# A change to a kernel

A Trainium2 kernel in Tile for eight cores. Each change is traced through the code before it is run; then its result is given, and at the end why.

## The inputs

From the reference program:

~~~python
kernel_name = 'mk_adaln_ffn_d2_seqx_r4_cb9d26'
~~~

The reference program's inputs, by name, type and shape, before any split over the cores:

~~~text
x: bfloat16 [4, 512, 256]
cond_8: bfloat16 [4, 8]
L0_cond_weight: bfloat16 [8, 256, 256]
L0_cond_mask: bfloat16 [256, 256]
L0_cond_bias: bfloat16 [256]
L0_ffn_router_w: bfloat16 [8, 256]
L0_ffn_expert_weights: bfloat16 [8, 256, 256]
L1_cond_W_base: bfloat16 [256, 256]
L1_cond_b_base: bfloat16 [256]
L1_cond_As: bfloat16 [8, 16, 256]
L1_cond_Bs: bfloat16 [8, 256, 16]
L1_ffn_gate_w: bfloat16 [256, 8]
L1_ffn_exp_gate: bfloat16 [8, 256, 352]
L1_ffn_exp_up: bfloat16 [8, 256, 352]
L1_ffn_exp_down: bfloat16 [8, 352, 256]
L1_ffn_sh_gate: bfloat16 [2, 256, 352]
L1_ffn_sh_up: bfloat16 [2, 256, 352]
L1_ffn_sh_down: bfloat16 [2, 352, 256]
~~~

## The kernel

This version passes the check below.

~~~python
from contextlib import ExitStack
from concourse import bass, mybir
from concourse.libnrt import (
    PhysicalAddress,
    get_dma_mask_from_physical,
    logical_to_physical_core_id,
)
BF = mybir.dt.bfloat16
F32 = mybir.dt.float32
ACT = mybir.ActivationFunctionType
OP = mybir.AluOpType
AX = mybir.AxisListType
CORES = [list(range(8))]
T = 256
D = 256
E = 8
F = 352
SENDS = (((0, 128, 0, 256),), ((0, 128, 0, 128), (0, 128, 128, 80), (0, 48, 208, 48), (48, 80, 208, 48)))
STORES = (((0, 128, 1),), ((0, 48, 3), (48, 80, 4)))
FCH = ((0, 128), (128, 128), (256, 96))
SLOTS = 128
WIDE = (0, 128, F - 128)
def input_shard_spec():
    return {
        "x": (("core_a", "core_b"), "hbm", None),
        "L0_cond_weight": (None, ("core_a", "core_b", "hbm"), None),
        "L0_cond_mask": (("core_a", "core_b", "hbm"), None),
    }
def kernel(tc, ins, outs):
    nc = tc.nc
    out = outs[0]
    out_rows = out[:, :, :].flatten_outer_dims().rearrange("(r c p) d -> p r c d", r=8, p=128)
    PE, DVE, ACTE, SP = (mybir.EngineType.PE, mybir.EngineType.DVE, mybir.EngineType.Activation, mybir.EngineType.SP)
    POOL = mybir.EngineType.Pool
    with (
        tc.sbuf_pool(name="const", bufs=1) as cp,
        tc.sbuf_pool(name="wts", bufs=1) as wp,
        tc.sbuf_pool(name="work", bufs=1) as sb,
        tc.sbuf_pool(name="rot", bufs=6) as rot,
        tc.psum_pool(name="ps", bufs=7) as ps,
        tc.psum_pool(name="ps1", bufs=1) as ps1,
        tc.tile_pool(name="dram", bufs=1, space=bass.MemoryType.DRAM) as dp,
    ):
        with tc.manual_schedule(engines={PE, DVE, ACTE, SP, POOL}):
            fins, gath = _compute(tc, ins, cp, wp, sb, rot, ps, ps1, dp)
        with tc.collective(replica_groups=CORES, shared_outs=[b[:] for b in gath], sems=sum(len(x) for x in SENDS)) as cc:
            n = 0
            for c, sends in enumerate(SENDS):
                for arm in tc.SwitchCoreId([POOL, SP, ACTE], n=256):
                    rank = arm.logical % 8
                    if rank == 0 and c == 0:
                        cc.wait_entry_barrier(synchronizes=[b[:] for b in gath])
                    if rank == 0:
                        nc.scalar.dma_start(out=out_rows[:, 0, c], in_=fins[c][:])
                        done = 0
                        for k, (p0, pn, need) in enumerate(STORES[c]):
                            rows = slice(p0, p0 + pn)
                            for m in range(done, need):
                                q0, qn, d0, dn = sends[m]
                                cc.wait_inc(
                                    cc.sems[n + m], 7 * 8, acquire=[gath[c][q0 : q0 + qn, :, d0 : d0 + dn]]
                                )
                            done = need
                            (nc.scalar if k % 2 else nc.sync).dma_start(out=out_rows[rows, 1:8, c], in_=gath[c][rows])
                        continue
                    me = arm.pa.phys
                    dst = logical_to_physical_core_id(arm.logical - rank, arm.node_id_4)
                    mask_ = get_dma_mask_from_physical(me, dst)
                    engines = [e for e in range(16) if mask_ >> e & 1][:8]
                    pa = PhysicalAddress.from_phys(dst, node_id=arm.node_id_4)
                    for m, (p0, pn, d0, dn) in enumerate(sends):
                        cc.remote_dma(
                            gath[c][p0 : p0 + pn, rank - 1, d0 : d0 + dn],
                            fins[c][p0 : p0 + pn, d0 : d0 + dn],
                            remote_sem=cc.sems[n + m],
                            pid=pa.pnc,
                            routing_id=pa.rid,
                            dma_engine_mask=sum(1 << e for e in engines),
                        )
                n += len(sends)
def _compute(tc, ins, cp, wp, sb, rot, ps, ps1, dp):
    PE, DVE, ACTE = (mybir.EngineType.PE, mybir.EngineType.DVE, mybir.EngineType.Activation)
    nc = tc.nc
    v, a, t, g = nc.vector, nc.scalar, nc.tensor, nc.gpsimd
    warm = cp.tile([128, D], BF, name="warm")
    v.memset(warm[:], 1.0)
    ones = warm[:, 0:128]
    ident = cp.tile([128, 128], BF, name="ident")
    g.affine_select(
        out=ident[:], in_=ones, pattern=[[-1, 128]], compare_op=OP.is_equal, fill=0.0, base=0, channel_multiplier=1
    )
    rows = cp.tile([128, D], BF, name="rows")
    v.memset(rows[:], 0.0)
    g.dma_start(out=rows[E : E + 1], in_=ins["L0_cond_bias"].rearrange("(a p) -> a p", a=1))
    g.dma_start(out=rows[0:E], in_=ins["L0_ffn_router_w"][:, :])
    wball = [cp.tile([128, 8, 32], BF, name=f"wball{tt}") for tt in range(2)]
    exchange = ExitStack()
    cc = exchange.enter_context(tc.collective(replica_groups=CORES, shared_outs=[b[:] for b in wball], sems=2))
    yall = cp.tile([128, 4, E], BF, name="yall")
    nc.sync.dma_start(out=yall[:], in_=ins["cond_8"][:, :].unsqueeze(0).to_broadcast([128, 4, E]))
    wsl = cp.tile([128, 2, D], BF, name="wsl")
    a.dma_start(out=wsl[:], in_=ins["L0_cond_weight"].rearrange("e (o h) t -> (e o) h t", h=2))
    mask = cp.tile([32, D], BF, name="mask")
    nc.sync.dma_start(out=mask[:], in_=ins["L0_cond_mask"][:, :])
    xn = cp.tile([128, 2, D], BF, name="xn")
    a.dma_start(out=xn[:], in_=ins["x"][0].rearrange("(c p) d -> p c d", p=128))
    Bs = cp.tile([128, 2, E, 16], BF, name="Bs")
    we = wp.tile([128, 2, E, D], BF, name="we")
    def load_expert(h, c):
        nc.sync.dma_start(
            out=we[:, c, 2 * h : 2 * h + 2],
            in_=ins["L0_ffn_expert_weights"][2 * h : 2 * h + 2, c * 128 : c * 128 + 128, :].rearrange("e p o -> p e o"),
        )
    for h, c in ((0, 0), (1, 0), (2, 0), (0, 1)):
        load_expert(h, c)
    a.preload_act_table(ACT.Exp)
    idle = ps.tile([128, D], F32, name="big")
    def keep_warm(n):
        for _ in range(n):
            t.matmul(idle[:], lhsT=ones, rhs=warm[:], start=True, stop=True)
    keep_warm(11)
    by_row = ident[:].rearrange("p (e o) -> p o e", e=E)
    rsel = cp.tile([128, 16], F32, name="rsel")
    v.tensor_reduce(out=rsel[:], in_=by_row, axis=AX.X, op=OP.add)
    esel = cp.tile([128, E], F32, name="esel")
    v.tensor_reduce(out=esel[:], in_=ident[:].rearrange("p (e o) -> p e o", e=E), axis=AX.X, op=OP.add)
    ysel = cp.tile([128, 4, E], F32, name="ysel")
    v.tensor_tensor(out=ysel[:], in0=yall[:], in1=esel[:].unsqueeze(1).to_broadcast([128, 4, E]), op=OP.mult)
    ycol = cp.tile([128, 4], F32, name="ycol")
    v.tensor_reduce(out=ycol[:], in_=ysel[:], axis=AX.X, op=OP.add)
    yrep = cp.tile([128, 4, 16], BF, name="yrep")
    v.tensor_tensor(
        out=yrep[:], in0=rsel[:].unsqueeze(1).to_broadcast([128, 4, 16]),
        in1=ycol[:].unsqueeze(2).to_broadcast([128, 4, 16]), op=OP.mult,
    )
    pw = [ps.tile([128, 4, 16, 2], F32, name="big") for tt in range(2)]
    def weighted_rows(tt):
        for h in range(2):
            t.matmul(
                pw[tt][:, :, :, h], lhsT=wsl[:, h, tt * 128 : tt * 128 + 128], rhs=yrep[:], start=True, stop=True
            )
    tpm = ps1.tile([128, 2, 32], BF, name="tp")
    for tt in range(2):
        t.transpose(tpm[:, tt], mask[:, tt * 128 : tt * 128 + 128], ident[0:32, 0:32])
    maskT = cp.tile([128, 2, 32], BF, name="maskT")
    v.tensor_copy(maskT[:], tpm[:])
    weighted_rows(0)
    weighted_rows(1)
    keep_warm(1)
    send = [cp.tile([128, 4, 2, 32], BF, name=f"send{tt}") for tt in range(2)]
    for tt in range(2):
        v.tensor_tensor(
            out=send[tt][:],
            in0=pw[tt][:].rearrange("p b o h -> p b (o h)").unsqueeze(2).to_broadcast([128, 4, 2, 32]),
            in1=maskT[:, tt].unsqueeze(1).unsqueeze(1).to_broadcast([128, 4, 2, 32]),
            op=OP.mult,
        )
    a.copy(we[0:1, 1, 2, 0:1], send[0][0:1, 0, 0, 0:1])
    idx = cp.tile([128, 128, E], BF, name="idx")
    g.tensor_copy(idx[:], ident[:].unsqueeze(2).to_broadcast([128, 128, E]))
    w1 = cp.tile([128, 2, 128], BF, name="w1")
    g.memset(w1[:], 0.0)
    ybc = cp.tile([128, E], BF, name="ybc")
    pid = g.partition_id()
    g.dma_start(out=ybc[:], in_=ins["cond_8"][bass.ds(pid // 2, 1), :].to_broadcast([128, E]))
    for tt in range(2):
        inc = cc.remote_dma_broadcast_einops(
            wball[tt][:], send[tt][:].rearrange("p b k f -> p (b k) f"), remote_sem=cc.sems[tt],
            rearrange="R p S f -> S p R f",
        )
    for tt in range(2):
        cc.wait_inc(cc.sems[tt], inc, acquire=[wball[tt][:]])
    exchange.close()
    for h, c in ((1, 1), (2, 1), (3, 0), (3, 1)):
        load_expert(h, c)
    for o in range(2):
        nc.sync.dma_start(out=Bs[:, o], in_=ins["L1_cond_Bs"][:, o * 128 : o * 128 + 128, :].rearrange("e p r -> p e r"))
    wbase = cp.tile([128, 2, D], BF, name="wbase")
    nc.sync.dma_start(out=wbase[:], in_=ins["L1_cond_W_base"].rearrange("(c p) t -> p c t", p=128))
    As = cp.tile([128, D], BF, name="As")
    nc.sync.dma_start(out=As[:], in_=ins["L1_cond_As"].rearrange("e r c -> (e r) c"))
    sgu = [[wp.tile([128, 2, F], BF, name=f"sgu{k}{i}") for i in range(2)] for k in range(2)]
    rgu = [wp.tile([128, 2, E, F], BF, name=f"rgu{k}") for k in range(2)]
    for i in range(2):
        for k, key in enumerate(("gate", "up")):
            nc.sync.dma_start(out=sgu[k][i][:], in_=ins["L1_ffn_sh_" + key][i].rearrange("(c p) f -> p c f", p=128))
    for e in range(E):
        for k, key in enumerate(("gate", "up")):
            nc.sync.dma_start(
                out=rgu[k][:, :, e], in_=ins["L1_ffn_exp_" + key][e].rearrange("(c p) f -> p c f", p=128)
            )
    sdn = [wp.tile([128, 3, D], BF, name=f"sdn{i}") for i in range(2)]
    for i in range(2):
        src = ins["L1_ffn_sh_down"][i]
        nc.sync.dma_start(out=sdn[i][:, 0:2], in_=src[0:256].rearrange("(c p) d -> p c d", p=128))
        nc.sync.dma_start(out=sdn[i][0:96, 2], in_=src[256:F])
    rdn = wp.tile([128, E, 3, D], BF, name="rdn")
    w1d = dp.tile([2 * E, T], BF, name="w1d")
    wbc = sb.tile([128, 2 * E, T], BF, name="wbc")
    def load_down(e):
        nc.sync.dma_start(out=rdn[:, e, 0:2], in_=ins["L1_ffn_exp_down"][e, 0:256].rearrange("(c p) d -> p c d", p=128))
        nc.sync.dma_start(out=rdn[32:128, e, 2], in_=ins["L1_ffn_exp_down"][e, 256:F])
    for e in range(4):
        load_down(e)
    rows1 = cp.tile([128, D], BF, name="rows1")
    v.memset(rows1[:], 0.0)
    g.dma_start(out=rows1[0:1], in_=ins["L1_cond_b_base"].rearrange("(a p) -> a p", a=1))
    gw = cp.tile([128, 2, E], BF, name="gw")
    g.dma_start(out=gw[:], in_=ins["L1_ffn_gate_w"].rearrange("(c p) e -> p c e", p=128))
    rwT = sb.tile([128, 2, E], BF, name="rwT")
    b1T = sb.tile([128, 2, 1], BF, name="b1T")
    xT = sb.tile([128, 2, T], BF, name="xT")
    tpx = ps.tile([128, 2, T], BF, name="big")
    for d in range(2):
        for c in range(2):
            t.transpose(tpx[:, d, c * 128 : c * 128 + 128], xn[:, c, d * 128 : d * 128 + 128], ident[:])
    a.copy(xT[:], tpx[:])
    keep_warm(2)
    px = [ps.tile([128, 2, 128], F32, name="big") for c in range(2)]
    for c in range(2):
        for o in range(2):
            t.matmul(
                px[c][:, o], lhsT=xn[:, c, o * 128 : o * 128 + 128], rhs=ident[:], start=o == 0, stop=False,
                skip_group_check=True,
            )
    ph = [ps.tile([128, T], F32, name="big") for o in range(2)]
    for o in range(2):
        t.matmul(
            ph[o][:], lhsT=rows[:, o * 128 : o * 128 + 128], rhs=ident[:, E : E + 1].to_broadcast([128, T]),
            start=True, stop=False,
        )
    keep_warm(1)
    h0b = sb.tile([128, 2, T], BF, name="h0b")
    h0l = sb.tile([128, 2, T], BF, name="h0l")
    for tt in range(2):
        for o in range(2):
            t.matmul(
                ph[o][:], lhsT=wball[tt][:, 4 * o : 4 * o + 4].rearrange("p r f -> p (r f)"), rhs=xT[:, tt],
                start=False, stop=tt == 1,
            )
    tpr = ps1.tile([128, 2, 128], BF, name="tp")
    for o in range(2):
        t.transpose(tpr[:, o], rows[:, o * 128 : o * 128 + 128], ident[:])
    for o in range(2):
        a.copy(h0b[:, o], ph[o][:])
    a.copy(rwT[:], tpr[:, :, 0:E])
    for o in (0, 1):
        v.tensor_tensor(out=h0l[:, o], in0=ph[o][:], in1=h0b[:, o], op=OP.subtract)
    G0 = sb.tile([128, E, D], BF, name="G0")
    G1 = sb.tile([128, 4, D], BF, name="G1")
    dg1 = sb.tile([128, 128, 4], BF, name="dg1")
    pend = {}
    def expert_pair(c, e, halves=(0, 1)):
        if 0 in halves:
            pend[c, e] = ps.tile([128, 2, D], F32, name="big")
        pg = pend[c, e]
        for h in halves:
            t.matmul(pg[:], lhsT=h0b[:, h, c * 128 : c * 128 + 128], rhs=we[:, h, e : e + 2], start=h == 0, stop=h == 1)
    def expert_copy(c, e):
        a.copy(G0[:, e : e + 2], pend.pop((c, e))[:])
    m8 = sb.tile([128, 2, 8], F32, name="m80")
    yprod = sb.tile([128, E], F32, name="yprod")
    yown = sb.tile([128, 1], F32, name="yown")
    v.scalar_tensor_tensor(
        out=yprod[:], in0=ybc[:], scalar=1.0, in1=esel[:], op0=OP.mult, op1=OP.mult, accum_out=yown[:, 0:1]
    )
    dl = sb.tile([128, 2, 2, 8], F32, name="dl0")
    ex = sb.tile([128, 2, 2, 8], F32, name="ex0")
    mk0 = sb.tile([128, 2, E], F32, name="mk0")
    em = sb.tile([128, 2, E], F32, name="em0")
    s8 = sb.tile([128, 2, 1], F32, name="s80")
    r8 = sb.tile([128, 2, 1], F32, name="r80")
    s2 = sb.tile([128, 2, 1], F32, name="s20")
    den = sb.tile([128, 2, 1], F32, name="den0")
    rd = sb.tile([128, 2, 1], F32, name="rd0")
    w0 = sb.tile([128, 2, E], BF, name="w0")
    q = sb.tile([128, 2, E], F32, name="q0")
    rb = sb.tile([128, 2], F32, name="rb0")
    dg = sb.tile([128, 128, E], BF, name="dg0")
    dr = sb.tile([128, 2, 128], BF, name="dr0")
    h0s = sb.tile([128, E, 2, 128], BF, name="h0s")
    x1T = sb.tile([128, 2, T], BF, name="x1T")
    h1 = sb.tile([128, 2, T], BF, name="h1")
    chunk = [slice(c * 128, c * 128 + 128) for c in range(2)]
    wide = [128, 2, E]
    Asy = sb.tile([128, D], BF, name="Asy")
    g.tensor_scalar(out=Asy[:], in0=As[:], scalar1=yown[:, 0:1], scalar2=None, op0=OP.mult)
    gath = [wp.tile([128, 7, D], BF, name=f"gath{c}") for c in range(2)]
    for b in gath:
        g.memset(b[:], 0.0)
    g.memset(rdn[0:32, :, 2], 0.0)
    slot = cp.tile([128, 128, 4], BF, name="slot")
    g.iota(slot[:], pattern=[[1, 128], [0, 4]], base=1, channel_multiplier=0, allow_small_or_imprecise_dtypes=True)
    upto = cp.tile([128, 128], BF, name="upto")
    g.affine_select(
        out=upto[:], in_=ones, pattern=[[1, 128]], compare_op=OP.is_ge, fill=0.0, base=0, channel_multiplier=-1
    )
    half = cp.tile([128, 1], F32, name="half")
    g.iota(half[:], pattern=[[0, 1]], base=1, channel_multiplier=1, allow_small_or_imprecise_dtypes=True)
    g.tensor_scalar(out=half[:], in0=half[:], scalar1=0.5, scalar2=None, op0=OP.mult)
    extra = sb.tile([128, 2, D], F32, name="extra")
    g.memset(extra[:], 0.0)
    for e in (0, 2, 4):
        expert_pair(0, e, (0,))
    plg = ps1.tile([128, 2, E], F32, name="tp")
    for c in range(2):
        for n, (h_, o) in enumerate([(h0b, 0), (h0b, 1), (h0l, 0), (h0l, 1)]):
            t.matmul(plg[:, c], lhsT=h_[:, o, c * 128 : c * 128 + 128], rhs=rwT[:, o, 0:E], start=n == 0, stop=n == 3)
    expert_pair(0, 0, (1,))
    expert_pair(0, 2, (1,))
    expert_pair(0, 4, (1,))
    for c in range(2):
        v.max(out=m8[:, c], in_=plg[:, c])
    v.tensor_tensor(out=dl[:, :, 0], in0=plg[:], in1=m8[:, :, 0:1].to_broadcast(wide), op=OP.subtract)
    v.tensor_tensor(out=dl[:, :, 1], in0=m8[:], in1=m8[:, :, 0:1].to_broadcast(wide), op=OP.subtract)
    a.activation(ex[:, :, 0], dl[:, :, 0], ACT.Exp)
    a.activation(ex[:, :, 1], dl[:, :, 1], ACT.Exp)
    v.tensor_tensor(out=mk0[:], in0=plg[:], in1=m8[:, :, 1:2].to_broadcast(wide), op=OP.is_ge)
    expert_copy(0, 0)
    expert_copy(0, 2)
    v.tensor_tensor(out=em[:], in0=ex[:, :, 0], in1=mk0[:], op=OP.mult)
    v.tensor_reduce(out=s8[:], in_=ex[:, :, 0], axis=AX.X, op=OP.add)
    v.tensor_tensor(out=s2[:], in0=ex[:, :, 1, 0:1], in1=ex[:, :, 1, 1:2], op=OP.add)
    v.scalar_tensor_tensor(out=den[:], in0=s8[:], scalar=1e-6, in1=s2[:], op0=OP.mult, op1=OP.add)
    v.reciprocal(rd[:], den[:])
    v.tensor_tensor(out=w0[:], in0=em[:], in1=rd[:].to_broadcast(wide), op=OP.mult)
    for e in (0, 4):
        v.tensor_tensor(
            out=dg[:, :, e : e + 4], in0=idx[:, :, e : e + 4],
            in1=w0[:, 0, e : e + 4].unsqueeze(1).to_broadcast([128, 128, 4]), op=OP.mult,
        )
    v.tensor_tensor(
        out=dg1[:], in0=idx[:, :, 0:4], in1=w0[:, 1, 0:4].unsqueeze(1).to_broadcast([128, 128, 4]), op=OP.mult
    )
    v.reciprocal(r8[:], s8[:])
    for c in range(2):
        v.scalar_tensor_tensor(
            out=q[:, c], in0=w0[:, c], scalar=r8[:, c], in1=ex[:, c, 0], op0=OP.mult, op1=OP.mult,
            accum_out=rb[:, c : c + 1],
        )
    for c in range(2):
        v.tensor_scalar(out=dr[:, c], in0=ident[:], scalar1=rb[:, c : c + 1], scalar2=None, op0=OP.mult)
    expert_copy(0, 4)
    expert_pair(0, 6)
    expert_pair(1, 0)
    expert_pair(1, 2)
    pb = ps.tile([128, 4, 128], F32, name="big")
    for k in range(4):
        t.matmul(
            pb[:, k], lhsT=w0[:, 1, k + 4 : k + 5].to_broadcast([128, 128]), rhs=ident[:], start=True, stop=True
        )
    tpb = ps1.tile([128, 4, 128], BF, name="tp")
    for c in range(2):
        t.transpose(tpb[:, c], Bs[:, c].rearrange("p e r -> p (e r)"), ident[:])
    for o in range(2):
        t.transpose(tpb[:, 2 + o], rows1[:, o * 128 : o * 128 + 128], ident[:])
    expert_copy(0, 6)
    BsT = sb.tile([128, D], BF, name="BsT")
    a.activation(BsT[:], tpb[:, 0:2].rearrange("p c o -> p (c o)"), ACT.Copy, scale=2.0)
    a.copy(b1T[:], tpb[:, 2:4, 0:1])
    a.copy(G1[:, 0:2], pend.pop((1, 0))[:])
    a.copy(G1[:, 2:4], pend.pop((1, 2))[:])
    for k in range(4, E):
        v.tensor_tensor(
            out=h0s[:, k], in0=h0b[:, :, chunk[1]], in1=pb[:, k - 4].unsqueeze(1).to_broadcast([128, 2, 128]), op=OP.mult
        )
    def bias_and_out(c):
        for o in range(2):
            t.matmul(px[c][:, o], lhsT=ones, rhs=dr[:, c], start=False, stop=True, skip_group_check=True)
        a.copy(x1T[:, :, chunk[c]], px[c][:])
    def combine0(es):
        for e in es:
            for o in range(2):
                t.matmul(
                    px[0][:, o], lhsT=G0[:, e, chunk[o]], rhs=dg[:, :, e], start=False, stop=False,
                    skip_group_check=True,
                )
    def combine1(es):
        for e in es:
            for o in range(2):
                t.matmul(
                    px[1][:, o], lhsT=G1[:, e, chunk[o]], rhs=dg1[:, :, e], start=False, stop=False,
                    skip_group_check=True,
                )
    def scaled1(e):
        for o in range(2):
            for h in range(2):
                t.matmul(
                    px[1][:, o], lhsT=we[:, h, e, chunk[o]], rhs=h0s[:, e, h], start=False, stop=False,
                    skip_group_check=True,
                )
    def condition(c):
        p1 = ps.tile([128, 2, 128], F32, name="big")
        for o in range(2):
            for k in range(2):
                t.matmul(p1[:, o], lhsT=w1T[:, k, chunk[o]], rhs=x1T[:, k, chunk[c]], start=k == 0, stop=k == 1)
        v.tensor_tensor(
            out=h1[:, :, chunk[c]], in0=p1[:], in1=b1T[:].to_broadcast([128, 2, 128]), op=OP.add
        )
    combine0(range(4))
    pwb = ps.tile([128, 2, D], F32, name="big")
    for c in range(2):
        for o in range(2):
            t.matmul(
                pwb[:, c, o * 128 : o * 128 + 128],
                lhsT=wbase[:, o, c * 128 : c * 128 + 128],
                rhs=ident[:],
                start=c == 0 and o == 0,
                stop=False,
                skip_group_check=True,
            )
    for c in range(2):
        t.matmul(
            pwb[:, c], lhsT=Asy[:, c * 128 : c * 128 + 128], rhs=BsT[:], start=False, stop=True, skip_group_check=True
        )
    w1T = sb.tile([128, 2, D], BF, name="w1T")
    a.copy(w1T[:], pwb[:])
    combine0(range(4, E))
    bias_and_out(0)
    combine1(range(4))
    scaled1(4)
    a.preload_act_table(ACT.Silu)
    condition(0)
    for e in range(5, E):
        scaled1(e)
    bias_and_out(1)
    plg = ps1.tile([128, 4, E], F32, name="tp")
    shared = [[ps.tile([128, 2, T], F32, name="big") for f in range(3)] for i in range(2)]
    def logits(c):
        for o in range(2):
            t.matmul(plg[:, c], lhsT=h1[:, o, chunk[c]], rhs=gw[:, o], start=o == 0, stop=o == 1)
    def shared_gate_up(i, c, chunks=(0, 1, 2)):
        for f in chunks:
            f0, fn = FCH[f]
            for k, w_ in enumerate((sgu[0][i], sgu[1][i])):
                for d in range(2):
                    t.matmul(
                        shared[i][f][0:fn, k, chunk[c]],
                        lhsT=w_[:, d, f0 : f0 + fn],
                        rhs=h1[:, d, chunk[c]],
                        start=d == 0,
                        stop=d == 1,
                    )
    sact = [sb.tile([128, 3, T], BF, name=f"sact{i}") for i in range(2)]
    def finish_shared(i, f):
        fn = FCH[f][1]
        s = rot.tile([128, T], BF, name="s")
        a.activation(s[0:fn], shared[i][f][0:fn, 0], ACT.Silu)
        v.tensor_tensor(out=sact[i][0:fn, f], in0=s[0:fn], in1=shared[i][f][0:fn, 1], op=OP.mult)
    logits(0)
    shared_gate_up(0, 0)
    condition(1)
    shared_gate_up(1, 0)
    logits(1)
    h1t = sb.tile([128, 2, D], BF, name="h1t")
    tph = ps.tile([128, 2, D], BF, name="big")
    for c in range(2):
        for d in range(2):
            t.transpose(tph[:, c, chunk[d]], h1[:, d, chunk[c]], ident[:])
    m81 = sb.tile([128, 2, 8], F32, name="m81")
    for c in range(2):
        v.max(out=m81[:, c], in_=plg[:, c])
    mk = sb.tile([128, 2, E], BF, name="mk1")
    v.tensor_tensor(out=mk[:], in0=plg[:, 0:2], in1=m81[:, :, 1:2].to_broadcast([128, 2, E]), op=OP.is_ge)
    a.copy(h1t[:], tph[:])
    sm = sb.tile([128, 2, 1], F32, name="sm1")
    v.tensor_tensor(out=sm[:], in0=m81[:, :, 0:1], in1=m81[:, :, 1:2], op=OP.add)
    u1 = sb.tile([128, 2, E], F32, name="u1")
    v.scalar_tensor_tensor(
        out=u1[:], in0=plg[:, 0:2], scalar=2.0, in1=sm[:].to_broadcast([128, 2, E]), op0=OP.mult, op1=OP.subtract
    )
    th = sb.tile([128, 2, E], F32, name="th1")
    a.activation(th[:], u1[:], ACT.Tanh, scale=0.5)
    shared_gate_up(0, 1, (0, 1))
    t.matmul(plg[:, 2], lhsT=upto[:], rhs=mk[:, 0], start=True, stop=True)
    t.matmul(plg[:, 3], lhsT=upto[:], rhs=mk[:, 1], start=True, stop=False)
    t.matmul(plg[:, 3], lhsT=ones, rhs=mk[:, 0], start=False, stop=True)
    shared_gate_up(0, 1, (2,))
    shared_gate_up(1, 1)
    v.tensor_tensor(out=w1[:, :, E : 2 * E], in0=plg[:, 2:4], in1=mk[:], op=OP.mult)
    sel = sb.tile([128, 2, 2, 128, 4], BF, name="sel")
    def select(c, q_):
        v.tensor_tensor(
            out=sel[:, c, q_], in0=slot[:],
            in1=w1[:, c, E + 4 * q_ : E + 4 * q_ + 4].unsqueeze(1).to_broadcast([128, 128, 4]), op=OP.is_equal,
        )
    xg = [sb.tile([128, 2, 128, 4], BF, name=f"xg{q_}") for q_ in range(2)]
    pxg = [None, None]
    def gather(q_):
        pxg[q_] = [ps.tile([128, 512], F32, name="big") for d in range(2)]
        for c in range(2):
            for d in range(2):
                t.matmul(
                    pxg[q_][d][:], lhsT=h1t[:, c, chunk[d]], rhs=sel[:, c, q_].rearrange("p s e -> p (s e)"),
                    start=c == 0, stop=c == 1,
                )
    def gather_copy(q_, d, engine_copy):
        engine_copy(xg[q_][:, d].rearrange("p s e -> p (s e)"), pxg[q_][d][:])
    select(0, 0)
    select(1, 0)
    most = sb.tile([128, 1], mybir.dt.int32, name="most")
    v.tensor_reduce(out=most[:], in_=plg[:, 3], axis=AX.X, op=OP.max)
    v.scalar_tensor_tensor(out=w1[:, :, 0:E], in0=th[:], scalar=1.0, in1=mk[:], op0=OP.add, op1=OP.mult)
    finish_shared(0, 0)
    finish_shared(0, 1)
    select(0, 1)
    select(1, 1)
    finish_shared(0, 2)
    gather(0)
    pt = ps1.tile([128, T], F32, name="tp")
    for c in range(2):
        t.matmul(pt[:, chunk[c]], lhsT=w1[:, c], rhs=ident[:], start=True, stop=True)
    w1s = sb.tile([2 * E, T], BF, name="w1s")
    finish_shared(1, 0)
    gather_copy(0, 0, a.copy)
    gather_copy(0, 1, v.tensor_copy)
    a.activation(w1s[:], pt[0 : 2 * E], ACT.Copy, scale=0.5)
    g.dma_start(out=w1d[:], in_=w1s[:])
    nc.sync.dma_start(out=wbc[:], in_=w1d[:].unsqueeze(0).to_broadcast([128, 2 * E, T]))
    for e in range(4, E):
        load_down(e)
    gather(1)
    finish_shared(1, 1)
    finish_shared(1, 2)
    gather_copy(1, 0, a.copy)
    gather_copy(1, 1, a.copy)
    act = [sb.tile([128, 3, 128], BF, name=f"act{e}") for e in range(E)]
    y1 = [sb.tile([128, D], BF, name=f"y1{e}") for e in range(E)]
    place = sb.tile([128, E, T], BF, name="place")
    def routed(e):
        q_, i = divmod(e, 4)
        pgu = [ps.tile([128, 3, 128], F32, name="big") for k in range(2)]
        for k in range(2):
            for f, f0 in enumerate(WIDE):
                for d in range(2):
                    t.matmul(
                        pgu[k][:, f], lhsT=rgu[k][:, d, e, f0 : f0 + 128], rhs=xg[q_][:, d, :, i], start=d == 0,
                        stop=d == 1,
                    )
        s = rot.tile([128, 3, 128], BF, name="s3")
        a.activation(s[:], pgu[0][:], ACT.Silu)
        v.tensor_tensor(out=act[e][:], in0=s[:], in1=pgu[1][:], op=OP.mult)
    def down_routed(e):
        py = ps.tile([128, D], F32, name="big")
        for f in range(3):
            t.matmul(py[:], lhsT=act[e][:, f], rhs=rdn[:, e, f], start=f == 0, stop=f == 2)
        a.copy(y1[e][:], py[:])
    def place_tokens(e):
        v.scalar_tensor_tensor(
            out=place[:, e], in0=wbc[:, E + e], scalar=half[:, 0:1], in1=wbc[:, e], op0=OP.is_equal, op1=OP.mult
        )
    for e in range(E):
        routed(e)
        if e > 0:
            down_routed(e - 1)
        if 3 <= e <= 6:
            place_tokens(2 * e - 6)
            place_tokens(2 * e - 5)
    down_routed(E - 1)
    more = nc.values_load(
        most[127:128, 0:1], engines=[PE, DVE, ACTE], skip_runtime_bounds_check_because="it is only compared"
    )
    with tc.If(more > SLOTS):
        slot2 = sb.tile([128, 128], BF, name="slot2")
        v.tensor_scalar(out=slot2[:], in0=slot[:, :, 0], scalar1=float(SLOTS), scalar2=None, op0=OP.add)
        half2 = sb.tile([128, 1], F32, name="half2")
        v.tensor_scalar(out=half2[:], in0=half[:], scalar1=SLOTS / 2, scalar2=None, op0=OP.add)
        sel2 = sb.tile([128, 2, 128], BF, name="sel2")
        xg2 = sb.tile([128, 2, 128], BF, name="xg2")
        s2_ = sb.tile([128, 128], BF, name="silu2")
        act2 = sb.tile([128, 3, 128], BF, name="act2")
        y2 = sb.tile([128, D], BF, name="y2")
        place2 = sb.tile([128, T], BF, name="place2")
        for e in range(E):
            for c in range(2):
                v.tensor_tensor(
                    out=sel2[:, c], in0=slot2[:], in1=w1[:, c, E + e : E + e + 1].to_broadcast([128, 128]),
                    op=OP.is_equal,
                )
            p2 = ps1.tile([128, 2, 128], F32, name="tp")
            for d in range(2):
                for c in range(2):
                    t.matmul(p2[:, d], lhsT=h1t[:, c, chunk[d]], rhs=sel2[:, c], start=c == 0, stop=c == 1)
            v.tensor_copy(xg2[:], p2[:])
            for f, f0 in enumerate(WIDE):
                p2 = ps1.tile([128, 2, 128], F32, name="tp")
                for k in range(2):
                    for d in range(2):
                        t.matmul(
                            p2[:, k], lhsT=rgu[k][:, d, e, f0 : f0 + 128], rhs=xg2[:, d], start=d == 0, stop=d == 1
                        )
                a.activation(s2_[:], p2[:, 0], ACT.Silu)
                v.tensor_tensor(out=act2[:, f], in0=s2_[:], in1=p2[:, 1], op=OP.mult)
            p2 = ps1.tile([128, D], F32, name="tp")
            for f in range(3):
                t.matmul(p2[:], lhsT=act2[:, f], rhs=rdn[:, e, f], start=f == 0, stop=f == 2)
            v.tensor_copy(y2[:], p2[:])
            v.scalar_tensor_tensor(
                out=place2[:], in0=wbc[:, E + e], scalar=half2[:, 0:1], in1=wbc[:, e], op0=OP.is_equal, op1=OP.mult
            )
            p2 = ps1.tile([128, 2, D], F32, name="tp")
            for c in range(2):
                t.matmul(p2[:, c], lhsT=place2[:, chunk[c]], rhs=y2[:], start=True, stop=True)
            v.tensor_tensor(out=extra[:], in0=p2[:], in1=extra[:], op=OP.add)
    steps = [(sact[i][0:fn, f], sdn[i][0:fn, f]) for i in range(2) for f, (_, fn) in enumerate(FCH)]
    steps += [(place[:, e], y1[e]) for e in range(E)]
    fins = [sb.tile([128, D], BF, name=f"fin{c}") for c in range(2)]
    def down(c, d0, dn):
        acc = ps.tile([128, dn], F32, name="big")
        for d in range(2):
            lo, hi = max(d0, d * 128), min(d0 + dn, d * 128 + 128)
            if lo < hi:
                t.matmul(
                    acc[:, lo - d0 : hi - d0], lhsT=x1T[:, d, chunk[c]], rhs=ident[:, lo - d * 128 : hi - d * 128],
                    start=lo == d0, stop=False, skip_group_check=True,
                )
        for n, (lhs, rhs) in enumerate(steps):
            t.matmul(
                acc[:], lhsT=lhs[:, chunk[c]], rhs=rhs[:, d0 : d0 + dn], start=False, stop=n == len(steps) - 1,
                skip_group_check=True,
            )
        v.tensor_tensor(out=fins[c][:, d0 : d0 + dn], in0=acc[:], in1=extra[:, c, d0 : d0 + dn], op=OP.add)
    down(0, 0, 256)
    down(1, 0, 128)
    down(1, 128, 80)
    down(1, 208, 48)
    return fins, gath
~~~

## The check

Each version is built for the chip and then run in the instruction-level simulator with its race detector on. The run must end, and the outputs must be finite and agree with the reference within bounds. A version can fail by a data race, a semaphore race, a deadlock, NaN or inf, wrong values, a read of memory that it has not written, or a refusal by the build. The simulator fills memory that was never written with NaN and refuses most reads of bytes that still belong to an earlier tile. Tile gives a tile its slot at its first write; tiles of one tag take their slots in the order in which the code first writes them, while other ready work may be reordered; a deadlock over slots is found when the kernel is built.

## Change 1, to the kernel above

~~~diff
--- before.py
+++ after.py
@@ -200,8 +200,6 @@
     def load_down(e):
         nc.sync.dma_start(out=rdn[:, e, 0:2], in_=ins["L1_ffn_exp_down"][e, 0:256].rearrange("(c p) d -> p c d", p=128))
         nc.sync.dma_start(out=rdn[32:128, e, 2], in_=ins["L1_ffn_exp_down"][e, 256:F])
-    for e in range(4):
-        load_down(e)
     rows1 = cp.tile([128, D], BF, name="rows1")
     v.memset(rows1[:], 0.0)
     g.dma_start(out=rows1[0:1], in_=ins["L1_cond_b_base"].rearrange("(a p) -> a p", a=1))
@@ -285,10 +283,6 @@
     wide = [128, 2, E]
     Asy = sb.tile([128, D], BF, name="Asy")
     g.tensor_scalar(out=Asy[:], in0=As[:], scalar1=yown[:, 0:1], scalar2=None, op0=OP.mult)
-    gath = [wp.tile([128, 7, D], BF, name=f"gath{c}") for c in range(2)]
-    for b in gath:
-        g.memset(b[:], 0.0)
-    g.memset(rdn[0:32, :, 2], 0.0)
     slot = cp.tile([128, 128, 4], BF, name="slot")
     g.iota(slot[:], pattern=[[1, 128], [0, 4]], base=1, channel_multiplier=0, allow_small_or_imprecise_dtypes=True)
     upto = cp.tile([128, 128], BF, name="upto")
@@ -298,6 +292,10 @@
     half = cp.tile([128, 1], F32, name="half")
     g.iota(half[:], pattern=[[0, 1]], base=1, channel_multiplier=1, allow_small_or_imprecise_dtypes=True)
     g.tensor_scalar(out=half[:], in0=half[:], scalar1=0.5, scalar2=None, op0=OP.mult)
+    gath = [wp.tile([128, 7, D], BF, name=f"gath{c}") for c in range(2)]
+    for b in gath:
+        g.memset(b[:], 0.0)
+    g.memset(rdn[0:32, :, 2], 0.0)
     extra = sb.tile([128, 2, D], F32, name="extra")
     g.memset(extra[:], 0.0)
     for e in (0, 2, 4):
@@ -478,6 +476,12 @@
     shared_gate_up(0, 1, (2,))
     shared_gate_up(1, 1)
     v.tensor_tensor(out=w1[:, :, E : 2 * E], in0=plg[:, 2:4], in1=mk[:], op=OP.mult)
+    v.scalar_tensor_tensor(out=w1[:, :, 0:E], in0=th[:], scalar=1.0, in1=mk[:], op0=OP.add, op1=OP.mult)
+    most = sb.tile([128, 1], mybir.dt.int32, name="most")
+    v.tensor_reduce(out=most[:], in_=plg[:, 3], axis=AX.X, op=OP.max)
+    pt = ps1.tile([128, T], F32, name="tp")
+    for c in range(2):
+        t.matmul(pt[:, chunk[c]], lhsT=w1[:, c], rhs=ident[:], start=True, stop=True)
     sel = sb.tile([128, 2, 2, 128, 4], BF, name="sel")
     def select(c, q_):
         v.tensor_tensor(
@@ -498,27 +502,23 @@
         engine_copy(xg[q_][:, d].rearrange("p s e -> p (s e)"), pxg[q_][d][:])
     select(0, 0)
     select(1, 0)
-    most = sb.tile([128, 1], mybir.dt.int32, name="most")
-    v.tensor_reduce(out=most[:], in_=plg[:, 3], axis=AX.X, op=OP.max)
-    v.scalar_tensor_tensor(out=w1[:, :, 0:E], in0=th[:], scalar=1.0, in1=mk[:], op0=OP.add, op1=OP.mult)
     finish_shared(0, 0)
     finish_shared(0, 1)
     select(0, 1)
     select(1, 1)
     finish_shared(0, 2)
     gather(0)
-    pt = ps1.tile([128, T], F32, name="tp")
-    for c in range(2):
-        t.matmul(pt[:, chunk[c]], lhsT=w1[:, c], rhs=ident[:], start=True, stop=True)
     w1s = sb.tile([2 * E, T], BF, name="w1s")
+    a.activation(w1s[:], pt[0 : 2 * E], ACT.Copy, scale=0.5)
+    a.dma_start(out=w1d[:], in_=w1s[:])
+    for e in range(2):
+        load_down(e)
+    nc.sync.dma_start(out=wbc[:], in_=w1d[:].unsqueeze(0).to_broadcast([128, 2 * E, T]))
+    for e in range(2, E):
+        load_down(e)
     finish_shared(1, 0)
     gather_copy(0, 0, a.copy)
-    gather_copy(0, 1, v.tensor_copy)
-    a.activation(w1s[:], pt[0 : 2 * E], ACT.Copy, scale=0.5)
-    g.dma_start(out=w1d[:], in_=w1s[:])
-    nc.sync.dma_start(out=wbc[:], in_=w1d[:].unsqueeze(0).to_broadcast([128, 2 * E, T]))
-    for e in range(4, E):
-        load_down(e)
+    gather_copy(0, 1, a.copy)
     gather(1)
     finish_shared(1, 1)
     finish_shared(1, 2)
@@ -549,18 +549,44 @@
         v.scalar_tensor_tensor(
             out=place[:, e], in0=wbc[:, E + e], scalar=half[:, 0:1], in1=wbc[:, e], op0=OP.is_equal, op1=OP.mult
         )
+    steps = [(sact[i][0:fn, f], sdn[i][0:fn, f]) for i in range(2) for f, (_, fn) in enumerate(FCH)]
+    fins = [sb.tile([128, D], BF, name=f"fin{c}") for c in range(2)]
+    def down_shared(c, d0, dn):
+        acc = ps.tile([128, dn], F32, name="big")
+        for d in range(2):
+            lo, hi = max(d0, d * 128), min(d0 + dn, d * 128 + 128)
+            if lo < hi:
+                t.matmul(
+                    acc[:, lo - d0 : hi - d0], lhsT=x1T[:, d, chunk[c]], rhs=ident[:, lo - d * 128 : hi - d * 128],
+                    start=lo == d0, stop=False, skip_group_check=True,
+                )
+        for lhs, rhs in steps:
+            t.matmul(
+                acc[:], lhsT=lhs[:, chunk[c]], rhs=rhs[:, d0 : d0 + dn], start=False, stop=False, skip_group_check=True
+            )
+        return acc
+    def scatter(acc, c, d0, dn):
+        for e in range(E):
+            t.matmul(
+                acc[:], lhsT=place[:, e, chunk[c]], rhs=y1[e][:, d0 : d0 + dn], start=False, stop=e == E - 1,
+                skip_group_check=True,
+            )
+        v.tensor_tensor(out=fins[c][:, d0 : d0 + dn], in0=acc[:], in1=extra[:, c, d0 : d0 + dn], op=OP.add)
     for e in range(E):
         routed(e)
-        if e > 0:
-            down_routed(e - 1)
-        if 3 <= e <= 6:
-            place_tokens(2 * e - 6)
-            place_tokens(2 * e - 5)
+        if e > 1:
+            down_routed(e - 2)
+        if e >= 4:
+            place_tokens(2 * e - 8)
+            place_tokens(2 * e - 7)
+        if e == 5:
+            more = nc.values_load(
+                most[127:128, 0:1], engines=[PE, DVE, ACTE], skip_runtime_bounds_check_because="it is only compared"
+            )
+    down_routed(E - 2)
+    acc = down_shared(0, 0, 256)
     down_routed(E - 1)
-    more = nc.values_load(
-        most[127:128, 0:1], engines=[PE, DVE, ACTE], skip_runtime_bounds_check_because="it is only compared"
-    )
-    with tc.If(more > SLOTS):
+    with tc.If(more > SLOTS, preferred_fallthrough_block=False):
         slot2 = sb.tile([128, 128], BF, name="slot2")
         v.tensor_scalar(out=slot2[:], in0=slot[:, :, 0], scalar1=float(SLOTS), scalar2=None, op0=OP.add)
         half2 = sb.tile([128, 1], F32, name="half2")
@@ -602,26 +628,7 @@
             for c in range(2):
                 t.matmul(p2[:, c], lhsT=place2[:, chunk[c]], rhs=y2[:], start=True, stop=True)
             v.tensor_tensor(out=extra[:], in0=p2[:], in1=extra[:], op=OP.add)
-    steps = [(sact[i][0:fn, f], sdn[i][0:fn, f]) for i in range(2) for f, (_, fn) in enumerate(FCH)]
-    steps += [(place[:, e], y1[e]) for e in range(E)]
-    fins = [sb.tile([128, D], BF, name=f"fin{c}") for c in range(2)]
-    def down(c, d0, dn):
-        acc = ps.tile([128, dn], F32, name="big")
-        for d in range(2):
-            lo, hi = max(d0, d * 128), min(d0 + dn, d * 128 + 128)
-            if lo < hi:
-                t.matmul(
-                    acc[:, lo - d0 : hi - d0], lhsT=x1T[:, d, chunk[c]], rhs=ident[:, lo - d * 128 : hi - d * 128],
-                    start=lo == d0, stop=False, skip_group_check=True,
-                )
-        for n, (lhs, rhs) in enumerate(steps):
-            t.matmul(
-                acc[:], lhsT=lhs[:, chunk[c]], rhs=rhs[:, d0 : d0 + dn], start=False, stop=n == len(steps) - 1,
-                skip_group_check=True,
-            )
-        v.tensor_tensor(out=fins[c][:, d0 : d0 + dn], in0=acc[:], in1=extra[:, c, d0 : d0 + dn], op=OP.add)
-    down(0, 0, 256)
-    down(1, 0, 128)
-    down(1, 128, 80)
-    down(1, 208, 48)
+    scatter(acc, 0, 0, 256)
+    for d0, dn in ((0, 128), (128, 80), (208, 48)):
+        scatter(down_shared(1, d0, dn), 1, d0, dn)
     return fins, gath
~~~

### Trace

1. The hunks, in order.
 - The early `load_down(0..3)` is removed from the SP queue.
 - The `gath` tiles, their memsets and `g.memset(rdn[0:32, :, 2], 0.0)` move below `half` on GpSimd.
 - The `w1[:, :, 0:E]` write, `most` and `pt` (tag "tp", one buffer) move ahead of the selects.
 - `w1s`, the `w1d` store (now on ACT) and the `wbc` load move ahead of `finish_shared(1, 0)`. All eight `load_down` calls surround `wbc`. `gather_copy(0, 1)` goes to ACT.
 - `down` is split into `down_shared` and `scatter`. `down_routed` lags by two, `place_tokens` starts at e = 4, and `values_load` sits at e = 5.
 - `acc` for chunk 0 (tag "big", seven buffers) is open across the `If`, which gains `preferred_fallthrough_block=False`.
 - The tail is rewritten as a loop.

2. `rdn`. Are all bytes written before `down_routed` reads them? The new calls cover `range(2)` and `range(2, E)`, so e = 0..7. Each writes `rdn[:, e, 0:2]` and `rdn[32:128, e, 2]`; the memset writes partitions 0..31 of slice 2 for every e. The union is the full `[128, 3, 256]` per expert. The memset and the loads touch disjoint partitions of slice 2. The first reader, `down_routed(0)`, is written after all of these, so its dependencies are recorded on them.

3. `gath`. The memsets still run inside `_compute`, before the final collective opens with `shared_outs=[b[:] for b in gath]`, and rank 0 keeps `cc.wait_entry_barrier(synchronizes=...)`. What changes on GpSimd is the neighbours: `slot`, `upto` and `half` now come earlier. They read `ones` and one another, never `gath`. `half` is written by iota and rewritten in place by `tensor_scalar` with the same partitions on the same cores. Nothing there depended on the memsets.

4. The "tp" slot. Does `pt` overwrite a live `plg`? The readers of `plg` are `v.max`, `mk`, `u1`, the `w1[:, :, E:2E]` product and `most`. All are written before the `pt` matmuls in the new order, so the release of `plg` waits on DVE's `most`. Could DVE be waiting for PE work behind `pt`? Before `most`, DVE needs `plg[:, 2]` and `plg[:, 3]`, issued on PE before `shared_gate_up(0, 1, (2,))`, and `th`, which ACT computes from `u1`. None is behind `pt`, so no cycle forms.

5. Contents of `pt`. `lhsT=w1[:, c]` covers 128 columns: 0..7 and 8..15 come from the two DVE writes, both above it now, and the rest from `g.memset(w1[:], 0.0)`. The two `start=True` matmuls use columns 0..127 and 128..255 of a single bank. The second clears bits and not data, as the Trainium skill's PSUM page states, and nothing accumulates afterwards. `pt[0 : 2 * E]` therefore holds 16 finite rows.

6. ACT order. It issues the three Silus of shared expert 0, then `w1s`, the `w1d` store, the Silu of (1,0), and both gather copies. `w1s` needs `pt`, issued on PE before `gather(0)`. The `w1d` store reads a tile ACT just wrote; issue order would not be enough, but the data edge is tracked on `w1s` as on any tile. The store is BF16 to BF16 without a cast, which suits the hardware queue. `wbc` reads the pool tile `w1d`, so the SP load carries a wait on the store's completion. SP has only six rdn loads behind it, and the store needs none of them.

7. Slots of "big" around the gathers. The six `shared` tiles and `tph` make seven. `a.copy(h1t)` releases `tph`, and `finish_shared(0, 0..2)` frees three more, for four free. `gather(0)` takes two and `gather(1)` the other two. `routed(0)` takes two, available after `finish_shared(1, 0)` and the copies of `pxg[0]`. Do those copies wait on PE work after `routed(0)`? They need only `gather(0)`. Both `gather_copy(0, ·)` write disjoint `d` halves of `xg[0]`. The slots always come free.

8. The expert loop by hand.
 - e = 0, 1: `routed` only.
 - e = 2: `down_routed(0)`.
 - e = 4: `down_routed(2)`, places 0 and 1.
 - e = 5: `down_routed(3)`, places 2 and 3, then `values_load`.
 - e = 7: `down_routed(5)`, places 6 and 7.
 - After the loop: 6, then the shared part, then 7.

 All `y1[0..7]` and `place[0..7]` are thus written before any `scatter`. `act` and `y1` are one tile per expert, so the lag overwrites nothing. `rot` has six buffers against a single use each trip. `values_load` names PE, DVE and ACT, and `most` was written by DVE long before. The value is compared only at the `If`; no printed line rewrites it.

9. `acc` across the `If`. `down_shared(0, 0, 256)` starts with `start` at lo = 0, then lo = 128 without it. The latter finds clear bits and overwrites; later matmuls add. Could the branch clear those bits? Its matmuls write `p2` in `ps1`, another bank, and a first matmul clears only its own bank. `down_routed(7)` takes another "big" slot, since `acc` is still read by `scatter`. The partial sum survives either branch. One slot held leaves six, and each later phase needs few.

10. The chunk 1 pieces. (0, 128): only d = 0, lo = 0 starts. (128, 80): d = 0 gives lo = hi = 128 and is skipped; d = 1 starts at 128, identity columns 0..79. (208, 48): d = 1, columns 80..127. Each then gets six shared steps and eight scatter steps, the same fourteen as the old `steps`. `fins[1]` columns 0..127, 128..207 and 208..255 match `SENDS`. The final add has one PSUM input and `extra` in SBUF. `extra` is memset before and altered only in the branch, which still precedes every scatter.

11. The `If` keyword. How `tc.If` treats `preferred_fallthrough_block=False` is not printed. The name speaks of block layout, and no shown line makes it a change of condition. It remains an unseen point.

12. Weighing. No fault follows from the printed lines. The riskiest new access is `acc`, an accumulation left open across the branch; the separate `ps1` tile for `p2` and the single `start=lo == d0` close it. Next is the `w1d` round trip, closed by the tracked edges on `w1s` and `w1d`. The forecast is that the version should build, end and agree with the reference.

Verdict before the run: it passes the check (chance of passing: 88 in 100).

### Result

The version passed the check.

## Why change 1 passed

A near version deadlocked:

~~~text
concourse.bass_interp.DeadlockException: Deadlock detected!
Tile tp_542 (needed by I-543, InstMatmult from kernel.py::480) is waiting for a slot of tag 'tp' (without tag= or offset=, a tile's tag is its name) of pool 'ps1' (bufs=1); all of that tag's slots are held by tp_454.
If the tiles on a line above must be live at the same time, raise bufs= for their tag or give some of them another tag.
Core 0, ins I-544, InstMatmult from kernel.py::480 deadlocked waiting for instruction I-543, InstMatmult from kernel.py::480 to start in instruction I-544
[cut]
~~~

From that version to this one:

~~~diff
--- before.py
+++ after.py
@@ -476,9 +476,11 @@
     shared_gate_up(0, 1, (2,))
     shared_gate_up(1, 1)
-    pt = ps1.tile([128, T], F32, name="tp")
-    for c in range(2):
-        t.matmul(pt[:, chunk[c]], lhsT=w1[:, c], rhs=ident[:], start=True, stop=True)
     v.tensor_tensor(out=w1[:, :, E : 2 * E], in0=plg[:, 2:4], in1=mk[:], op=OP.mult)
     v.scalar_tensor_tensor(out=w1[:, :, 0:E], in0=th[:], scalar=1.0, in1=mk[:], op0=OP.add, op1=OP.mult)
+    most = sb.tile([128, 1], mybir.dt.int32, name="most")
+    v.tensor_reduce(out=most[:], in_=plg[:, 3], axis=AX.X, op=OP.max)
+    pt = ps1.tile([128, T], F32, name="tp")
+    for c in range(2):
+        t.matmul(pt[:, chunk[c]], lhsT=w1[:, c], rhs=ident[:], start=True, stop=True)
     sel = sb.tile([128, 2, 2, 128, 4], BF, name="sel")
     def select(c, q_):
@@ -501,6 +503,4 @@
     select(0, 0)
     select(1, 0)
-    most = sb.tile([128, 1], mybir.dt.int32, name="most")
-    v.tensor_reduce(out=most[:], in_=plg[:, 3], axis=AX.X, op=OP.max)
     finish_shared(0, 0)
     finish_shared(0, 1)
~~~

The place that could most easily break is the single "tp" slot, where `pt` follows `plg`. Tile gives `pt` its slot at its first write, and it must wait until every reader of `plg` has finished. In this version the last of those readers, `v.tensor_reduce(out=most[:], in_=plg[:, 3], ...)`, and both `w1` writes stand above the `pt` matmuls. None of them needs anything from `pt`.

In the near version the `pt` matmuls stood above both `w1` writes. They read the zeroed `w1`, so the DVE product `in0=plg[:, 2:4]`, which overwrites `w1`, had to wait until `pt`'s matmuls had read it. That same product is also a reader of `plg`, whose slot `pt` needed. Each waited for the other. The message prints the slot half: `tp_542`, needed by I-543, waits while "all of that tag's slots are held by tp_454". That `tp_454` is `plg` and that the `w1` overwrite closes the cycle is read from the code. The rule that a tile's slot comes free only after all its accessors comes from the language's release rule, and `bufs=1` from the code.

On a chip. No chip run of this version is shown, and a pass in the simulator leaves that open.

The trace in hindsight. The forecast was right. Steps 4 and 5 decided it: the `plg` readers and both `w1` writes precede `pt`. Step 6 is false in "SP has only six rdn loads behind it": six `load_down` calls follow `wbc`, each with two `dma_start`, so twelve. Step 3 is false in that the tiles "read `ones` and one another": `upto` reads `ones`, `half` rereads itself, and the `slot` iota reads no tile. Step 12 ranked `acc` across the branch as riskiest; the near run broke at `pt`. Step 11 rested on lines left out, the `If` keyword; the pass settles that the build takes it, for the simulator.

To carry over. When a tile of a one-buffer tag is moved earlier, list every accessor of the tile that holds the slot, writes as well as reads, and check that none of them must wait for the new tile's own instructions, including by overwriting an operand those instructions read, or, under `manual_schedule`, for work behind those instructions on their engine.
